# A change to a kernel

A Trainium2 kernel in raw Bass. Each change is traced through the code before it is run; then its result is given, and at the end why.

## The inputs

The reference program's inputs, by name, type and shape:

~~~text
L0_attn_x: float32 [2, 512, 256]
L0_attn_w_qkv: float32 [768, 256]
L0_attn_w_out: float32 [256, 256]
L0_ffn_Wg: float32 [16, 256]
L0_ffn_W1: float32 [16, 176, 256]
L0_ffn_W3: float32 [16, 176, 256]
L0_ffn_W2: float32 [16, 256, 176]
L0_ffn_Ws1: float32 [352, 256]
L0_ffn_Ws3: float32 [352, 256]
L0_ffn_Ws2: float32 [256, 352]
L0_c: float32 [2, 256]
L0_wmod: float32 [256, 1536]
L1_attn_Wq: float32 [256, 256]
L1_attn_bq: float32 [256]
L1_attn_Wk: float32 [16, 256]
L1_attn_bk: float32 [16]
L1_attn_Wv: float32 [16, 256]
L1_attn_bv: float32 [16]
L1_attn_Wo: float32 [256, 256]
L1_attn_bo: float32 [256]
L1_ffn_w12: float32 [8, 256, 256]
L1_ffn_w3: float32 [8, 256, 128]
L1_ffn_router_w: float32 [8, 256]
L1_ffn_expert_bias: float32 [8]
L1_ffn_sw1: float32 [1024, 256]
L1_ffn_sw2: float32 [1024, 256]
L1_ffn_sw3: float32 [256, 1024]
L1_c: float32 [2, 256]
L1_wmod: float32 [256, 1536]
~~~

## The kernel

This version passes the check below. Parts that the changes do not touch are left out, as marked.

~~~python
from contextlib import ExitStack
import numpy as np
import concourse.bass as bass
from concourse import mybir
F32 = mybir.dt.float32
F32R = mybir.dt.float32r
BF16 = mybir.dt.bfloat16
I32 = mybir.dt.int32
ACT = mybir.ActivationFunctionType
ALU = mybir.AluOpType
X = mybir.AxisListType.X
P = 128
B, S, D = 2, 512, 256
KC = D // P
NT = S // P
H, DH = 16, 16
UNITS = B * H
WIN = 64
KEYS0 = P + WIN
NEG = -2.0 ** 100
EPS = 1e-5
SCALE = DH ** -0.5
VW = 2 * DH
# ... lines 24 to 31 left out
SLOTS = 4
QUADS = UNITS // SLOTS
BQ = QUADS // B
WIDTH1 = [2 * P, 2 * P, 3 * P, 4 * P]
BANK1 = [(0, 0), (0, 2 * P), (1, 0), (2, 0)]
ORDER1 = [0, 1, 3, 2]
SPAN1 = sum((NT - kb) * P for kb in range(NT))
START1 = {kb: sum((NT - j) * P for j in ORDER1[:i]) for i, kb in enumerate(ORDER1)}
O_BANK = [[6, 7], [6, 6]]
Y0_BANK = [[4, 5], [7, 7]]
XT_BANK = [[(4, 5), (6, 7)], [(4, 5), (2, 3)], [(6, 7), (6, 7)], [(7, 0), (2, 3)]]
SPAN0 = NT * KEYS0
EXPERTS = [16, 8]
INTER = [176, 128]
SHARED = [352, 1024]
SHT = [-(-n // P) for n in SHARED]
TILES = [SHT[l] + EXPERTS[l] * INTER[l] // P for l in range(2)]
GR = 16
EG = P // GR
HALVES = [n // EG for n in EXPERTS]
TW = 2 * D + D
SELK = 32
TAIL = [3, 2]
EARLY = 3
EU = 2 * EARLY
CONSTS = 36
RSQRT_MAGIC = float(0x5F3759DF)
def build(nc, io, out):
    ctx = ExitStack()
    with ctx:
        def sb(name, shape, dt=F32):
            return ctx.enter_context(nc.sbuf_tensor(name, shape, dt))
        def sem(name):
            return ctx.enter_context(nc.semaphore(name))
        PS = ctx.enter_context(nc.psum_tensor("PS", [P, 8, 512], F32))
        q_scr = [nc.dram_tensor(f"q{l}_scr", [UNITS, ROWSM, S], F32, kind="Internal").ap() for l in range(2)]
        k0_scr = nc.dram_tensor("k0_scr", [UNITS, 2, DH, S], F32, kind="Internal").ap()
        k1_scr = nc.dram_tensor("k1_scr", [B, 2, DH, S], F32, kind="Internal").ap()
        x = sb("x", [P, B, NT, D])
        ident = sb("ident", [P, P])
        identB = sb("identB", [P, P], BF16)
# ... lines 73 to 80 stand in the diff
        tri = sb("tri", [P, 16, 16])
        ct = sb("ct", [P, 2, KC, B])
        sc = sb("sc", [P, 2, KC, B])
        wmod = [sb(f"wmod{l}", [P, KC, 6 * D]) for l in range(2)]
        modT = sb("modT", [P, 2, 8, B])
        gate = sb("gate", [P, 2, 2, B, D])
        w_raw = sb("w_raw", [P, KC, 3 * D])
        w_flat = w_raw[:, :, :].rearrange("p k n -> p (k n)").rearrange("p (c n) -> p c n", n=D)
        wqkv = [sb(f"wqkv_{n}", [P, KC, 3 * D], F32R) for n in ("hi", "lo")]
        wout = [[sb(f"wout{l}_{n}", [P, OC, D], F32R) for n in ("hi", "lo")] for l in range(2)]
        wq1 = [sb(f"wq1_{n}", [P, KC, D], F32R) for n in ("hi", "lo")]
        wkv1 = sb("wkv1", [P, KC, P + DH])
        wg = [sb(f"wg{l}", [P, KC, EXPERTS[l]]) for l in range(2)]
        bq = sb("bq", [P, KC])
        bqs = sb("bqs", [P, KC])
        bk = sb("bk", [P, 1])
        bv = sb("bv", [P, DH])
        bo = sb("bo", [P, D])
        ebias = sb("ebias", [P, EXPERTS[1]])
        stats = sb("stats", [P, B, NT, 6])
        mv = sb("mv", [P, B, NT, 2])
        ve = sb("ve", [P, B, NT])
        rs = sb("rs", [P, B, NT])
        nt_ = sb("nt", [P, B, NT])
        nm = sb("nm", [P, B, NT])
        xn = sb("xn", [P, NT, D])
        hF = sb("hF", [P, KC, B, S])
        wmodF = [w[:, :, :].rearrange("p k n -> p (k n)") for w in wmod]
        w_rawF = w_raw[:, :, :].rearrange("p k n -> p (k n)")
        hFF = hF[:, :, :, :].rearrange("p k b t -> p (k b t)")
        gsign = hFF[:, 0:2 * B * D]
        cmpA, cmpB = (w.rearrange("p (t a b) -> p t a b", a=16, b=16)
                      for w in (wmod[0][:, :, :].rearrange("p k n -> p (k n)")[:, 0:B * NT * 16 * 16],
                                hF[:, :, :, :].rearrange("p k b t -> p (k b t)")))
        hR = [sb(f"h_{n}", [P, KC, B, S], F32R) for n in ("hi", "lo")]
        qkR = [sb(f"qk_{n}", [P, 4, S], F32R) for n in ("hi", "lo")]
        q0F = hF[:, :, :, :].rearrange("p k b t -> p (k b) t")
        qF = w_raw[:, :, :].rearrange("p k n -> p (k n)").rearrange("p (m t) -> p m t", t=S)
        q1R = [qkR, [w[:, :, :].rearrange("p k n -> p (k n)").rearrange("p (m t) -> p m t", t=S) for w in wqkv]]
        qk = [sb(f"qk_slot{s}", [P, 2 * S + WIN], F32R) for s in range(SLOTS)]
        k1 = sb("k1", [P, B, S], F32R)
        q_masked = sb("q_masked", [P, SLOTS * S], F32R)
        qm = [q_masked[:, s * S:(s + 1) * S] for s in range(SLOTS)]
        V = sb("V", [P, NT, UNITS, DH])
        Vs = [sb(f"V_slot{s}", [P, NT, VW]) for s in range(2 * SLOTS)]
        V1 = sb("V1", [P, NT, B, VW])
        nmx = sb("nmx", [P, UNITS * NT])
        mxT = [sb(f"mxT_{n}", [H * NT, B, P], F32R) for n in ("hi", "lo")]
        pr = [sb(f"pr{s}", [P, SPAN1]) for s in range(2)]
        probs = [[pr[0], pr[1], w_rawF[:, 0:SPAN0], w_rawF[:, SPAN0:], *(wmodF[0][:, i * SPAN0:(i + 1) * SPAN0] for i in range(SLOTS))],
# ... lines 131 to 133 left out
        o_parts = sb("o_parts", [P, 3, S])
        oF, oN = o_parts[:, 0, :], o_parts[:, 2, :]
        scb = oN.rearrange("p (n q) -> p n q", q=P)
        rden = sb("rden", [P, NT * VW // 8])
        oT = [[w[:, :, :, :].rearrange("p k b t -> p (k b t)").rearrange("p (c t) -> p c t", t=S) for w in hR],
              [w[:, :, :] for w in qkR]]
        mask_raw = pr[1][:, 0:3 * KEYS0 + 3 * P]
# ... lines 141 to 152 left out
        cT = sb("cT", [SELK, B, S], F32R)
# ... lines 154 to 159 left out
        csel_raw = pr[1][0:SELK, 3 * KEYS0 + 3 * P:3 * KEYS0 + 5 * P]
        gact = [pr[b][:, 0:S] for b in range(B)]
        gu = [pr[b][:, S:2 * S] for b in range(B)]
        hid = [xn[:, 2 * b:2 * b + 2, :].rearrange("p t d -> p (t d)") for b in range(B)]
        hidR = [[qkR[a][:, b, :] for a in range(2)] for b in range(B)]
        in_names = ["ct", "wmod0a", "wmod0b", "wmod1", "x0", "x1", "wqkv", "ident", "mask", "csel", "tri", "headmask", "wout0", "wq1",
# ... lines 166 to 174 left out
        sc_done = sem("sc_done")
        scb_done = sem("scb_done")
        mod_ps = sem("mod_ps")
        modT_taken = sem("modT_taken")
        gate_taken = sem("gate_taken")
        shifts1_taken = sem("shifts1_taken")
        stats_done = sem("stats_done")
        mv_done = sem("mv_done")
        rs_ready = sem("rs_ready")
        xn_ready = [sem(f"xn{b}_ready") for b in range(B)]
        xt_ready = sem("xt_ready")
        h_ready = [sem(f"h{b}_ready") for b in range(B)]
        hi_ready = sem("hi_ready")
        hl_ready = sem("hl_ready")
        proj = sem("proj")
        qhi = sem("qhi")
        qlo = sem("qlo")
        v_taken = sem("v_taken")
        v1_taken = sem("v1_taken")
        q0F_ready = sem("q0F_ready")
        qF_ready = sem("qF_ready")
        scr0_written = [sem(f"scr0_written{m}") for m in range(4)]
        scr1_written = sem("scr1_written")
        k1_loaded = sem("k1_loaded")
        y_ps = sem("y_ps")
        y_gated = sem("y_gated")
        x_new = sem("x_new")
        lg_ps = sem("lg_ps")
        z_ready = sem("z_ready")
        ez_ready = sem("ez_ready")
        cp_ready = sem("cp_ready")
        cT_ps = sem("cT_ps")
        cT_ready = sem("cT_ready")
        cB_ps = sem("cB_ps")
        cB_ready = sem("cB_ready")
        out_written = sem("out_written")
        at = []
# ... lines 212 to 218 stand in the diff
                "w0", "w1", "hi_w", "split", "g", "u", "silu", "gu", "hid", "hi", "lo", "w2",
                "early_hid", "early_lo")})
        ORDER0 = ((0, 1, 2, 3), (0, 2, 1, 3))
        LOOPS = [(TILES[l] - TAIL[l]) // 2 for l in range(2)]
        SPANS = [[(2, LOOPS[0])], [(2, SHT[1] // 2), (SHT[1] // 2, LOOPS[1])]]
        ORDER1Q = (2, 0, 1)
        BANKS1 = ((1, 6, 0, 4), (7, 6, 6, 7))
        PROJECTED1 = ((0, 2), (0, 3), (0, 0), (0, 1), (1, 2), (1, 0), (1, 1), (1, 3))
        def apart(l, i):
            return isinstance(i, int) and (2 <= i < 4 or i > TILES[l] - TAIL[l])
        def weights(l, i, s):
            return fwE[i % 2] if apart(l, i) else fwR[s]
        def tail(l):
            n, first = TAIL[l], TILES[l] - TAIL[l]
            return [(2 * first + k, k // n, first + k % n) for k in range(2 * n)]
        def routed(l, p, s):
            return 2 * p + s >= SHT[l]
        block = ctx.enter_context(nc.Block())
        def store_maxima(eng, l, b):
            for part, done in ((0, "mhi"), (1, "mlo")):
                eng.wait_ge(at[l][done], b + 1)
                eng.dma_start(q_scr[l][b * H:(b + 1) * H, ROWS + part, :].rearrange("u (t q) -> u t q", q=P),
                              mxT[part][:, b, :].bitcast(F32)).then_inc(at[l][f"mw{b}"], 16)
        @block.sync
        def _(sp):
            def load(name, dst, src):
                sp.dma_start(dst, src).then_inc(loaded[name], 16)
            load("ct", ct[:, :, :, :], io["ct"])
            for b in range(B):
                load(f"x{b}", x[:, b, :, :], io["x"][b * S:(b + 1) * S, :].rearrange("(t p) d -> p t d", p=P))
            w0 = io["wmod0"].rearrange("(k p) n -> p k n", p=P)
            load("wmod0a", wmod[0][:, :, 0:2 * D], w0[:, :, 0:2 * D])
            load("ident", ident[:, :], io["ident"])
            load("wqkv", w_raw[:, :, :], io["wqkv"].rearrange("k p n -> p k n"))
            load("wmod0b", wmod[0][:, :, 2 * D:], w0[:, :, 2 * D:])
            load("mask", mask_raw, io["mask"])
            load("csel", csel_raw, io["csel"])
# ... lines 256 to 266 left out
            for n, (name, w) in enumerate((("wout0", OC), ("wq1", KC), ("wout1", OC))):
# ... lines 268 to 283 left out
            for b in range(B):
# ... lines 285 to 287 left out
                for i, m in enumerate(ORDER0[b]):
# ... lines 289 to 298 left out
            def load_keys_major(l, u):
                s = u % SLOTS
                if u >= SLOTS:
                    sp.wait_ge(at[l]["st"], u - 3)
                sp.dma_start(qk[s][0:ROWSM, 0:S].bitcast(F32), q_scr[l][u, :, :]).then_inc(at[l][f"qk{s}"], 16)
                if l == 0:
                    rows = k0_scr[u, :, :, :].rearrange("r d t -> (r d) t")
                    for half in range(2):
                        sp.dma_start(qk[s][half * ROWS // 2:(half + 1) * ROWS // 2, S + WIN:].bitcast(F32), rows)\
                            .then_inc(at[l][f"qk{s}"], 16)
            def load_attention(l):
                for b in range(B):
                    sp.wait_ge(at[l][f"mw{b}"], 16 * 2)
# ... lines 312 to 332 left out
            for b in range(B):
                for r in range(2):
                    sp.dma_start(k1[32 * r:32 * r + 32, b, :].bitcast(F32),
# ... lines 336 to 340 left out
            sp.wait_ge(at[0]["st"], UNITS)
            load_attention(1)
            load_ffn_rest(1)
            for b in range(B):
                for i in range(2):
                    sp.wait_ge(x_new, 2 * B * 3 + 2 * b + i + 1)
                    rows = slice(b * S + i * S // 2, b * S + (i + 1) * S // 2)
# ... lines 348 to 351 left out
        def _(pool):
# ... lines 353 to 357 left out
            for tile in [cparts[:, :, :, :], V1[:, :, :, :], zeroR[:, :].bitcast(F32), k1[:, :, :].bitcast(F32), zeroB[:, :]] \
                    + [t[:, :].bitcast(F32) for t in qk] + [t[:, :, :] for t in Vs]:
                nc.gpsimd.memset(tile, 0.0).then_inc(consts, 1)
            pool.wait_ge(loaded["ident"], 16)
            nc.gpsimd.tensor_copy(identB[:, :], ident[:, :]).then_inc(consts, 1)
            pool.wait_ge(loaded["mask"], 16)
            for to, (start, end) in ((0, (0, 2)), (2, (1, 3)), (4, (2, 5))):
                nc.gpsimd.tensor_copy(maskB[:, to * KEYS0:(to + end - start) * KEYS0],
                                      mask_raw[:, start * KEYS0:end * KEYS0]).then_inc(consts, 1)
            pool.wait_ge(loaded["csel"], 16)
            nc.gpsimd.tensor_copy(cselR[:, :, :].rearrange("p h q -> p (h q)"), csel_raw).then_inc(consts, 1)
            pool.wait_ge(consts, CONSTS - 14)
            for tile in [V1[:, :, :, DH:DH + 1]] + [t[:, :, DH:DH + 1] for t in Vs]:
                nc.gpsimd.memset(tile, 1.0).then_inc(consts, 1)
            for i, rows in enumerate([k1[ROWS:ROWSM, :, :]] + [t[ROWS:ROWSM, S + WIN:] for t in qk]):
                pool.wait_ge(consts, CONSTS - 5 + i)
                nc.gpsimd.memset(rows.bitcast(F32), 1.0).then_inc(consts, 1)
            pool.wait_ge(consts, CONSTS)
            for name, pair, raw in (("wout0", wout[0], w_flat[:, 0:OC, :]), ("wq1", wq1, w_flat[:, 0:KC, :]),
                                    ("wout1", wout[1], w_flat[:, 0:OC, :])):
                pool.wait_ge(loaded[name], 16)
                then(nc.gpsimd.tensor_copy(pair[0][:, :, :], raw))
                nc.gpsimd.tensor_tensor(pair[1][:, :, :], raw, pair[0][:, :, :].bitcast(F32), ALU.subtract)\
                    .then_inc(split, 1)
            def ge(s, value):
                if not (isinstance(value, int) and value <= 0):
                    pool.wait_ge(s, value)
            def take_values(g):
                if g >= 2:
                    pool.wait_ge(at[0]["o"], g - 1)
                for s in range(SLOTS):
                    nc.gpsimd.tensor_tensor(Vs[SLOTS * (g % 2) + s][:, :, 0:DH], V[:, :, SLOTS * g + s, :],
                                            zeroR[:, 0:NT * DH].bitcast(F32).rearrange("p (t d) -> p t d", d=DH), ALU.add)\
                        .then_inc(at[0]["vs"], 1)
            def out_low(l, g):
                pool.wait_ge(at[l]["oh"], g + 1)
                b, c = g // BQ, g % BQ
                nc.gpsimd.tensor_tensor(oT[b][1][:, c, :], oN, oT[b][0][:, c, :].bitcast(F32), ALU.subtract)\
                    .then_inc(at[l]["ol"], 1)
            def attention(l):
# ... lines 398 to 410 stand in the diff
                    pool.wait_ge(f[f"w{s}"], 16)
                    pool.wait_ge(f["hi_w"], i + 1)
                else:
                    pool.wait_ge(f["hi_w"], i + 1)
                w = weights(l, i, s)
                nc.gpsimd.tensor_tensor(w[1], fw[s][:, :], w[0].bitcast(F32), ALU.subtract)\
                    .then_inc(f["split"], 1)
            def early_unit(l, u, b):
                f = ff[l]
                pool.wait_ge(f["hi"], u + 1)
                nc.gpsimd.tensor_tensor(hidR[b][1], hid[b], hidR[b][0].bitcast(F32), ALU.subtract)\
                    .then_inc(f["early_lo"], 1)
            for l in range(2):
                attention(l)
                for u in range(EU):
                    early_unit(l, u, u % 2)
                    if u == EARLY - 1:
                        weights_low(l, EARLY, EARLY % 2)
                with pool.Fori(2, LOOPS[l]) as p:
                    for s in range(2):
                        weights_low(l, 2 * p + s, s)
                for i in range(2 * LOOPS[l], TILES[l]):
                    weights_low(l, i, i % 2)
        @block.tensor
        def _(pe):
            def ge(s, value):
                if not (isinstance(value, int) and value <= 0):
                    pe.wait_ge(s, value)
            PASSES = ((0, 0), (0, 1), (1, 0))
            def product(dst, left, right, chunks, **flags):
                n, total = 0, chunks * len(PASSES)
                for c in range(chunks):
                    for a, b in PASSES:
                        ins = nc.tensor.matmul(dst, left(a, c), right(b, c), start=n == 0, stop=n == total - 1)
                        n += 1
                return ins
            def shifts(l, j, bank):
                col = (0, 1, 3, 4)[j // 2] * D + (j % 2) * P
                for k in range(KC):
                    ins = nc.tensor.matmul(PS[:, bank, (l * 8 + j) * B:(l * 8 + j + 1) * B], wmod[l][:, k, col:col + P],
# ... lines 451 to 468 left out
            def gates(l, which=(0, 1)):
# ... lines 470 to 473 left out
                for g in which:
                    for b in range(B):
                        col = (2, 5)[g] * D
                        for k in range(KC):
                            ins = nc.tensor.matmul(PS[:, GATE_BANK[l][g], b * D:(b + 1) * D],
                                                   scb[:, k * B + b, :],
                                                   wmod[l][:, k, col:col + D], start=k == 0, stop=k == KC - 1)
                if 1 in which:
                    ins.then_inc(mod_ps, 1)
            def norm_transposes(n, batches=range(B)):
                for b in batches:
# ... lines 485 to 491 left out
                    if n == 3 and b == 0:
                        pe.wait_ge(at[1]["p"], UNITS - 1)
# ... lines 494 to 502 left out
            def project0(b, m):
# ... lines 504 to 510 left out
                bank = BANK0[b][m]
                if m < 4:
                    product(PS[:, bank, :], lambda a, c: wqkv[a][:, c, m * P:(m + 1) * P],
                            lambda a, c: hR[a][:, c, b, :], KC).then_inc(proj, 1)
                    return
                for j in range(2):
                    t = 2 * (m - 4) + j
                    ins = product(PS[:, bank, j * D:(j + 1) * D], lambda a, c: hR[a][:, c, b, t * P:(t + 1) * P],
                                  lambda a, c: wqkv[a][:, c, 2 * D:3 * D], KC)
                ins.then_inc(proj, 1)
            def project1(b, m):
# ... lines 522 to 529 left out
                elif b and m != 1:
                    pe.wait_ge(qF_ready, {2: 3, 0: 3, 3: 5}[m])
                elif b:
                    pe.wait_ge(qF_ready, 4)
                bank = BANKS1[b][m]
                if m < 2:
                    ins = product(PS[:, bank, :], lambda a, c: wq1[a][:, c, m * P:(m + 1) * P],
                                  lambda a, c: hR[a][:, c, b, :], KC)
                elif m == 2:
                    for c in range(KC):
                        ins = nc.tensor.matmul(PS[:, bank, :], wkv1[:, c, 0:P], hF[:, c, b, :],
                                               start=c == 0, stop=c == KC - 1)
                else:
                    for t in range(NT):
                        for c in range(KC):
                            ins = nc.tensor.matmul(PS[:, bank, t * DH:(t + 1) * DH], hF[:, c, b, t * P:(t + 1) * P],
                                                   wkv1[:, c, P:], start=c == 0, stop=c == KC - 1)
                ins.then_inc(proj, 1)
            def filler(count, bank):
                for _ in range(count):
                    nc.tensor.matmul(PS[:, bank, :], zeroB[:, :], maskB[:, 0:S], start=True, stop=True)
            def scores(l, g, s, b):
                a = at[l]
                u = 4 * g + s
                ge(a["qm"], u + 1)
                if l == 0:
                    k = qkR[0][:, bass.ds(2 + (g - BQ * b) // 2, 1), :].rearrange("p m t -> p (m t)")
                    for t in range(NT):
                        bank, col = 2 * (s % 2) + t // 2, (t % 2) * KEYS0
                        if t % 2 == 0:
                            ge(a["mxd"], 2 * (u - 2) + t // 2 + 1)
                            nc.tensor.matmul(PS[:, bank, 0:2 * KEYS0], identB[:, :], mask0[t // 2], start=True, stop=True)
                        before = WIN * (t > 0)
                        ins = nc.tensor.matmul(PS[:, bank, col + WIN - before:col + KEYS0], qm[s][:, t * P:(t + 1) * P],
                                               k[:, t * P - before:(t + 1) * P], start=False, stop=True,
                                               skip_group_check=True)
                        if t % 2:
                            ins.then_inc(a["s"], 1)
                    return
                ge(a["mxd"], 3 * (u - 1))
                first = 3 * (s % 2)
                def products(qt):
                    bank, col = BANK1[qt]
                    nc.tensor.matmul(PS[:, first + bank, col:col + WIDTH1[qt]], qm[s][:, qt * P:(qt + 1) * P],
                                     q1R[b][0][:, 2, 0:WIDTH1[qt]], start=col == 0, stop=True, skip_group_check=col > 0)
# ... lines 575 to 581 stand in the diff
                masked(1).then_inc(a["s"], 1)
                products(2)
                products(3)
                masked(2).then_inc(a["s"], 1)
                masked(3).then_inc(a["s"], 1)
            def max_rows(l, b):
                a = at[l]
                pe.wait_ge(a["mxd"], (2, 3)[l] * H * (b + 1))
                if b:
                    pe.wait_ge(a["mlo"], 1)
                nc.tensor.transpose(PS[0:H * NT, MAX_BANK[l], 0:P], nmx[:, b * H * NT:(b + 1) * H * NT], ident[:, :])\
                    .then_inc(a["mt"], 1)
            def local_maxima(beside):
                pe.wait_ge(consts, CONSTS)
                pe.wait_ge(qlo, 4)
                for b in range(B):
                    if b:
                        pe.wait_ge(v_taken, 2)
                        filler(8, 4)
                    pe.wait_ge(qhi, (4, 6)[b])
                    for s in range(SLOTS):
                        scores(0, BQ * b, s, b)
                        for work in beside[b][s]:
                            work()
                    if b:
                        max_rows(0, 0)
                        pe.wait_ge(qhi, 4 * B)
                    with pe.Fori(BQ * b + 1, BQ * (b + 1)) as g:
                        for s in range(SLOTS):
                            scores(0, g, s, b)
                max_rows(0, 1)
            def causal_maxima():
                later = {1: (0, 1), 3: (1, 2), 5: (1, 0), 7: (1, 1), 9: (1, 3)}
                project1(0, 2)
                pe.wait_ge(y_gated, 2 * B * 2)
                project1(0, 3)
                project1(0, 0)
# ... lines 619 to 622 left out
                for i in range(H):
                    if i == 1:
                        pe.wait_ge(v1_taken, 1)
                    elif i == 8:
                        pe.wait_ge(qhi, 4 * B + 3)
                    scores(1, i // SLOTS, i % SLOTS, 0)
                    if i in later:
                        project1(*later[i])
                pe.wait_ge(qhi, 4 * B + 6)
                pe.wait_ge(v1_taken, 2)
                for s in range(SLOTS):
                    scores(1, BQ, s, 1)
                    if s % 2:
                        gates(1, (s // 2,))
                pe.wait_ge(gate_taken, 4)
                max_rows(1, 0)
                with pe.Fori(BQ + 1, 2 * BQ) as g:
                    for s in range(SLOTS):
                        scores(1, g, s, 1)
                filler(7, 7)
                max_rows(1, 1)
            def keys_major(l, u):
                a = at[l]
                s, b = u % SLOTS, u // H
                pe.wait_ge(a[f"qk{s}"], (48, 16)[l] * (u // SLOTS + 1))
                if u >= 2:
                    pe.wait_ge(a["p"], u - 1)
                if l == 0:
                    for kb in range(NT):
                        bank, col = 2 * (s % 2) + kb // 2, (kb % 2) * KEYS0
                        if kb % 2 == 0:
                            nc.tensor.matmul(PS[:, bank, 0:2 * KEYS0], identB[:, :], mask0T, start=True, stop=True)
                        ins = nc.tensor.matmul(PS[:, bank, col:col + KEYS0], qk[s][:, S + WIN + kb * P:S + WIN + (kb + 1) * P],
                                               qk[s][:, kb * P:kb * P + KEYS0], start=False, stop=True,
                                               skip_group_check=True)
                    ins.then_inc(a["st"], 1)
                    return
                first = 3 * (s % 2)
# ... lines 661 to 681 stand in the diff
                        if l == 0:
                            col, n = kb * KEYS0, min(KEYS0, S - kb * P)
                            v = Vs[slot][:, kb, :]
                        else:
                            col, n = START1[kb], S - kb * P
                            v = V1[:, kb, g // BQ, :]
                        ins = nc.tensor.matmul(PS[s * VW:(s + 1) * VW, O_BANK[l][g % 2], kb * P:kb * P + n], v,
                                               probs[l][slot][:, col:col + n],
                                               start=kb == 0, stop=kb == NT - 1, skip_group_check=True,
                                               tile_position=(0, s * VW))
                if blocks[-1] == NT - 1:
                    ins.then_inc(a["o"], 1)
            def project_out(l, b, chunks, first, tiles=range(NT)):
                for t in tiles:
                    bank = Y1_BANK + t // 2 if b else Y0_BANK[l][t // 2]
                    dst = PS[:, bank, (t % 2) * D:(t % 2 + 1) * D]
                    for c in chunks:
                        for i, (a, w) in enumerate(PASSES):
                            start = first and c == chunks[0] and i == 0
                            ins = nc.tensor.matmul(dst, oT[b][a][:, c, t * P:(t + 1) * P], wout[l][w][:, c, :],
                                                   start=start, stop=c == OC - 1 and i == len(PASSES) - 1,
                                                   skip_group_check=not first)
                    if t % 2 and chunks[-1] == OC - 1:
                        ins.then_inc(y_ps, 1)
            def values_pass(l):
                if l == 0:
                    shifts_rest0()
                    gates(0)
                else:
                    filler(10, 7)
                for s in range(2):
                    keys_major(l, s)
                pe.wait_ge(at[l]["mlo"], B)
                if l == 0:
                    pe.wait_ge(gate_taken, 2)
                for s in range(2, SLOTS):
                    keys_major(l, s)
                for g in range(1, QUADS):
                    keys_major(l, SLOTS * g)
                    keys_major(l, SLOTS * g + 1)
                    values(l, g - 1, (0,))
                    keys_major(l, SLOTS * g + 2)
# ... lines 724 to 727 left out
                    keys_major(l, SLOTS * g + 3)
                    if g == BQ + 1:
                        pe.wait_ge(split, (1, 3)[l])
                        pe.wait_ge(at[l]["ol"], BQ)
# ... lines 732 to 741 left out
            def out_projection(l):
                zero(Y1_BANK, Y1_BANK + 1)
                pe.wait_ge(at[l]["ol"], QUADS - 1)
                project_out(l, 1, range(OC - 1), False)
                pe.wait_ge(at[l]["ol"], QUADS)
                project_out(l, 1, range(OC - 1, OC), False)
            def logits(l, b):
                E = EXPERTS[l]
# ... lines 750 to 772 left out
            def zero(*banks):
                for bank in banks:
                    nc.tensor.matmul(PS[:, bank, :], zeroB[:, :], maskB[:, 0:S], start=True, stop=True)
            def ffn(l):
                f = ff[l]
                n = 2 * l + 1
                def down(u, b, w):
# ... lines 780 to 783 left out
                    for t in range(NT):
                        for i, (a, v) in enumerate(PASSES):
                            ins = nc.tensor.matmul(PS[:, 2 * b + t // 2, (t % 2) * D:(t % 2 + 1) * D],
                                                   hidR[u % 2 if isinstance(u, int) else b][a][:, t * P:(t + 1) * P],
                                                   w[v][:, 2 * D:], start=False, stop=True, skip_group_check=True)
                    ins.then_inc(f["w2"], 1)
                def up(u, b, w, tile, halves=(0, 1)):
                    ge(f["split"], tile + 1)
                    for i in halves:
                        if i == 0:
                            ge(f["silu"], u)
                        elif isinstance(u, int) and u <= EU:
# ... lines 796 to 867 left out
        def _(act):
# ... lines 869 to 905 left out
            def mask_q(l, b, g, s):
                a = at[l]
# ... lines 908 to 913 left out
            def mask_first(l, b):
                act.wait_ge(qhi, 4 * b + 2)
                act.wait_ge(loaded["headmask"], 16)
                for s in range(SLOTS):
                    mask_q(l, b, BQ * b, s)
            def mask_rest(l, b):
                with act.Fori(BQ * b + 1, BQ * (b + 1)) as g:
                    for s in range(SLOTS):
                        mask_q(l, b, g, s)
            def max_high(l, b):
                a = at[l]
# ... lines 925 to 946 left out
            act.wait_ge(at[0]["s"], 2 * H)
# ... lines 948 to 959 left out
            def exponentials(l, u):
                a = at[l]
                g, h, slot = u // SLOTS, u % 2, u % (2 * SLOTS)
                if g >= 2 and u % SLOTS == 0:
                    act.wait_ge(a["o"], g - 1)
                act.wait_ge(a["st"], u + 1)
                if l == 0:
                    nc.scalar.activation(
                        probs[l][slot][:, 0:SPAN0].rearrange("p (a k) -> p a k", k=2 * KEYS0),
                        PS[:, 2 * h:2 * h + 2, 0:2 * KEYS0], ACT.Exp)\
# ... lines 970 to 972 left out
                nc.scalar.activation(probs[l][slot][:, 0:SPAN1], flat[:, 0:SPAN1], ACT.Exp).then_inc(a["p"], 1)
            def attention(l):
# ... lines 975 to 977 left out
                for u in range(UNITS):
                    exponentials(l, u)
                    if u in (2 * SLOTS - 1, 3 * SLOTS - 1, 7 * SLOTS - 2):
                        i = u // SLOTS - 1 if u < 4 * SLOTS else 2
# ... lines 982 to 990 left out
            def weights_high(l, p, s):
# ... lines 992 to 998 left out
                elif isinstance(i, int) and i == 3:
                    act.wait_ge(y_ps, 4 * l + 4)
                elif isinstance(i, int) and i == 4:
                    act.wait_ge(f["w2"], EARLY + 1)
                elif not apart(l, i):
# ... lines 1004 to 1016 left out
            def ffn(l):
# ... lines 1018 to 1083 left out
                first = units[0][2]
                pair(LOOPS[l] - 1, True, None, first + 1)
                for u, b, i in units[:-1]:
                    unit(u, u % 2, True)
                    if u == units[0][0] and TAIL[l] > 2:
                        weights_high(l, (first + 2) // 2, (first + 2) % 2)
# ... lines 1090 to 1107 left out
            def take_q1(b, m):
# ... lines 1109 to 1112 left out
                bank = BANKS1[b][m]
                bias, scale = (bqs[:, m:m + 1], SCALE) if m < KC else (bk[:, :], 1.0)
                nc.scalar.activation(qF[:, m, :], PS[:, bank, :], ACT.Identity, bias=bias, scale=scale).then_inc(qF_ready, 1)
# ... lines 1116 to 1120 left out
            later = {5: (0, 1), 7: (1, 2), 9: (1, 0), 11: (1, 1)}
            for i in range(H):
                if i in (0, 8):
                    act.wait_ge(qhi, 4 * B + (2 if i == 0 else 3))
                mask_q(1, 0, i // SLOTS, i % SLOTS)
                if i == 1:
                    modulate(2, 1)
                elif i == 2:
                    h_high(2, 1)
                elif i in later:
                    take_q1(*later[i])
            act.wait_ge(qhi, 4 * B + 6)
            for s in range(SLOTS):
# ... lines 1134 to 1140 left out
        def _(dve):
# ... lines 1142 to 1151 left out
            def spread_silu(l):
                nc.vector.tensor_copy(scb[:, :, :], sc[:, l, :, :].rearrange("p k b -> p (k b)").unsqueeze(2)
                                      .to_broadcast([P, KC * B, P])).then_inc(scb_done, 1)
# ... lines 1155 to 1228 left out
            def maxima(l, g, s):
                a = at[l]
                u = 4 * g + s
                h = s % 2
                if l == 0:
                    for i in range(2):
                        ge(a["s"], 2 * u + i + 1)
                        nc.vector.tensor_reduce(nmx[:, bass.ds(NT * u + 2 * i, 2)],
                                                PS[:, 2 * h + i, 0:2 * KEYS0].rearrange("p (t k) -> p t k", k=KEYS0),
                                                X, ALU.max, negate=True).then_inc(a["mxd"], 1)
                    return
                for bank, qt, k, w in ((0, 0, 2, 2 * P), (1, 2, 1, 3 * P), (2, 3, 1, 4 * P)):
                    ge(a["s"], 3 * u + bank + 1)
                    nc.vector.tensor_reduce(nmx[:, bass.ds(NT * u + qt, k)],
                                            PS[:, 3 * h + bank, 0:k * w].rearrange("p (t k) -> p t k", k=w),
                                            X, ALU.max, negate=True).then_inc(a["mxd"], 1)
            def max_low(l, b):
                a = at[l]
# ... lines 1247 to 1249 left out
            def outputs(l, g):
                a = at[l]
                blocks = oF.rearrange("p (j c) -> p j c", c=VW)
# ... lines 1253 to 1255 left out
                nc.vector.reciprocal(rden[:, :], blocks[:, :, DH]).then_inc(a["rd"], 1)
                dve.wait_ge(a["rd"], g + 1)
                tt(blocks[:, :, 0:DH], blocks[:, :, 0:DH], rden[:, :].unsqueeze(2).to_broadcast([P, NT * VW // 8, DH]),
                   ALU.mult).then_inc(a["on"], 1)
                dve.wait_ge(a["on"], g + 1)
                ge(a["ol"], g)
                nc.vector.transpose(oN, oF).then_inc(a["od"], 1)
                dve.wait_ge(a["od"], g + 1)
                if l:
                    nc.vector.memset(oN[:, 0:1], 0.0).then_inc(a["oz"], 1)
                    dve.wait_ge(a["oz"], g + 1)
                nc.vector.tensor_copy(oT[g // BQ][0][:, g % BQ, :], oN).then_inc(a["oh"], 1)
            def maxima_first(l, b):
                for s in range(SLOTS):
                    maxima(l, BQ * b, s)
            def maxima_rest(l, b):
                with dve.Fori(BQ * b + 1, BQ * (b + 1)) as g:
                    for s in range(SLOTS):
# ... lines 1274 to 1280 left out
            for i, m in enumerate(ORDER0[1]):
# ... lines 1282 to 1292 left out
            def gate_and_add(l, which, b, i, bank):
                k = 2 * B * (2 * l + which) + 2 * b + i
                y = PS[:, bank, :].rearrange("p (t d) -> p t d", d=D)
                tmp = ytmp[1 - b if which else b][:, 2 * i:2 * i + 2, :]
                tt(tmp, y, gate[:, l, which, b, :].unsqueeze(1).to_broadcast([P, 2, D]), ALU.mult).then_inc(y_gated, 1)
# ... lines 1298 to 1304 left out
            def add_output_bias():
                dve.wait_ge(loaded["bo"], 16)
                gated_bias = ytmp[0][:, 0:B, :]
                then(tt(gated_bias, gate[:, 1, 0, :, :], bo[:, :].unsqueeze(1).to_broadcast([P, B, D]), ALU.mult))
                for b in range(B):
                    ins = tt(x[:, b, :, :], x[:, b, :, :], gated_bias[:, b, :].unsqueeze(1).to_broadcast([P, NT, D]), ALU.add)
                then(ins)
            def attention_outputs(l):
# ... lines 1313 to 1329 left out
                first = gate_and_add(l, 0, 1, 0, Y1_BANK)
                dve.wait_ge(y_ps, 4 * l + 4)
                last = gate_and_add(l, 0, 1, 1, Y1_BANK + 1)
                first()
# ... lines 1334 to 1345 left out
            def ranks(values, k, m, tril, chosen=None):
                A, Bv = cmpA[:, :, 0:m, 0:m], cmpB[:, :, 0:m, 0:m]
                shape = [P, B * NT, m, m]
                own = values.unsqueeze(3).to_broadcast(shape)
                other = values.unsqueeze(2).to_broadcast(shape)
                tt(A, other, own, ALU.is_gt)
                then(tt(Bv, other, own, ALU.is_equal))
                then(tt(Bv, Bv, tril[:, 0:m, 0:m].unsqueeze(1).to_broadcast(shape), ALU.mult))
# ... lines 1354 to 1364 left out
            def router0():
                E, G, T = EXPERTS[0], 4, B * NT
                dve.wait_ge(lg_ps, 1)
                raw = PS[:, LOGIT_BANK, 0:T * E].rearrange("p (t e) -> p t e", e=E)
                then(nc.vector.tensor_reduce(r4[0][:, :], raw, X, ALU.max))
                tt(lg[:, :, :], raw, r4[0][:, :].unsqueeze(2).to_broadcast([P, T, E]), ALU.subtract).then_inc(z_ready, 1)
# ... lines 1371 to 1373 left out
                then(tt(prob[:, :, :], ez[:, :, :], r4[1][:, :].unsqueeze(2).to_broadcast([P, T, E]), ALU.mult))
                then(nc.vector.tensor_reduce(gs[:, :, :], prob[:, :, :].rearrange("p t (g e) -> p t g e", e=E // G), X, ALU.max))
                ranks(gs[:, :, :], 2, G, tri, gs[:, :, :])
                spread = gs[:, :, :].rearrange("p t g -> p (t g)").unsqueeze(2).to_broadcast([P, T * G, E // G])
# ... lines 1378 to 1380 left out
                for t in range(T):
                    ins = nc.vector.max(top[:, t, :], masked[:, t, :])
                then(ins)
                for t in range(T):
# ... lines 1385 to 1389 left out
                shape = [P, T, E, 4]
                then(tt(hits, iota[:, :].unsqueeze(1).unsqueeze(3).to_broadcast(shape),
                        top[:, :, 0:4].unsqueeze(2).to_broadcast(shape), ALU.is_equal))
# ... lines 1393 to 1397 left out
            def router1():
                E, T = EXPERTS[1], B * NT
# ... lines 1400 to 1402 left out
                then(tt(masked[:, :, 0:E], s, ebias[:, :].unsqueeze(1).to_broadcast([P, T, E]), ALU.add))
# ... lines 1404 to 1409 left out
                then(tt(masked[:, :, 0:E], prob[:, :, 0:E], r4[0][:, :].unsqueeze(2).to_broadcast([P, T, E]), ALU.mult))
# ... lines 1411 to 1413 left out
            def ffn(l):
# ... lines 1415 to 1470 left out
                first = half_out(1, 0)
                last = half_out(1, 1)
                if l == 0:
                    first()
# ... lines 1475 to 1477 left out
                    normalise(2, 1)
            attention_outputs(0)
            router0()
            spread_silu(1)
            ffn(0)
            dve.wait_ge(loaded["bv"], 16)
            dve.wait_ge(consts, CONSTS)
            def q1_low(b, m):
                dve.wait_ge(qhi, 4 * B + 3 * b + ORDER1Q.index(m) + 1)
                tt(q1R[b][1][:, m, :], qF[:, m, :], q1R[b][0][:, m, :].bitcast(F32), ALU.subtract).then_inc(qlo, 1)
            def take_v1(b):
                dve.wait_ge(proj, 6 * B + PROJECTED1.index((b, 3)) + 1)
                tt(V1[:, :, b, 0:DH], PS[:, BANKS1[b][3], 0:NT * DH].rearrange("p (t d) -> p t d", d=DH),
                   bv[:, :].unsqueeze(1).to_broadcast([P, NT, DH]), ALU.add).then_inc(v1_taken, 1)
            q1_low(0, 2)
            take_v1(0)
            q1_low(0, 0)
            later = {2: lambda: h_low(2, 1), 6: lambda: q1_low(0, 1), 8: lambda: q1_low(1, 2), 10: lambda: q1_low(1, 0),
                     12: lambda: q1_low(1, 1), 13: lambda: take_v1(1)}
            for i in range(H):
                maxima(1, i // SLOTS, i % SLOTS)
                if i in later:
                    later[i]()
            maxima_first(1, 1)
            max_low(1, 0)
            maxima_rest(1, 1)
            max_low(1, 1)
            gate_steps(1)
            add_output_bias()
            attention_outputs(1)
            router1()
            ffn(1)
def shape_tables():
    q = np.arange(P)[:, None]
    c = np.arange(KEYS0)[None, :]
    band = (c >= q) & (c <= q + WIN)
    later = np.where(band, 0.0, NEG)
# ... lines 1515 to 1521 stand in the diff
    expert = np.arange(2)[None, :, None] * EG + np.arange(P)[None, None, :] // GR
    csel = ((k == expert) | (k == 16 + expert)).astype(np.float32).reshape(SELK, 2 * P)
    return {"ident": np.eye(P, dtype=np.float32), "mask": mask, "tri": np.ascontiguousarray(tri),
            "headmask": headmask, "csel": csel}
def chunked_T(w):
    return np.ascontiguousarray(w.T.reshape(KC, P, w.shape[0]))
def by_output_rows(w):
    w = np.pad(w.T.reshape(H, DH, D), ((0, 0), (0, VW - DH), (0, 0)))
    return np.ascontiguousarray(w.reshape(OC, P, D))
def ffn_tiles(l, routed, shared):
    tiles = []
    for r, sh in zip(routed, shared):
        sh = np.pad(sh, ((0, SHT[l] * P - sh.shape[0]), (0, 0)))
        r = r.reshape(HALVES[l], EG, INTER[l] // GR, GR, D).transpose(2, 0, 1, 3, 4).reshape(-1, D)
        tiles.append(np.concatenate([sh, r], 0).reshape(TILES[l], P, D))
    up = [w.transpose(0, 2, 1).reshape(TILES[l], KC, P, P).transpose(0, 2, 1, 3).reshape(TILES[l], P, D) for w in tiles[:2]]
    return np.ascontiguousarray(np.concatenate(up + [tiles[2]], 2))
def kernel(**inputs):
    import concourse.bacc as bacc
    from concourse.bass_utils import run_bass_kernel_spmd as run
    i = {k: np.asarray(v) for k, v in inputs.items()}
    tables = shape_tables()
    arrays = {
        "x": i["L0_attn_x"].reshape(B * S, D),
        "ct": np.ascontiguousarray(np.stack([i[f"L{l}_c"] for l in range(2)], 0).transpose(2, 0, 1)
                                   .reshape(KC, P, 2, B).transpose(1, 2, 0, 3)),
        "wmod0": i["L0_wmod"], "wmod1": i["L1_wmod"],
        "wqkv": chunked_T(i["L0_attn_w_qkv"]), "wout0": by_output_rows(i["L0_attn_w_out"]),
        "wq1": chunked_T(i["L1_attn_Wq"]),
        "wkv1": chunked_T(np.concatenate([np.tile(i["L1_attn_Wk"], (P // DH, 1)), i["L1_attn_Wv"]], 0)),
        "wout1": by_output_rows(i["L1_attn_Wo"]),
        "wg0": chunked_T(i["L0_ffn_Wg"]), "wg1": chunked_T(i["L1_ffn_router_w"]),
        "bq": np.ascontiguousarray(i["L1_attn_bq"].reshape(KC, P).T), "bk": np.tile(i["L1_attn_bk"], P // DH).reshape(P, 1),
        "bv": i["L1_attn_bv"], "bo": i["L1_attn_bo"], "ebias": i["L1_ffn_expert_bias"],
        "ffn0": ffn_tiles(0, [i["L0_ffn_W1"], i["L0_ffn_W3"], i["L0_ffn_W2"].transpose(0, 2, 1)],
                          [i["L0_ffn_Ws1"], i["L0_ffn_Ws3"], i["L0_ffn_Ws2"].T]),
        "ffn1": ffn_tiles(1, [i["L1_ffn_w12"][:, :INTER[1]], i["L1_ffn_w12"][:, INTER[1]:], i["L1_ffn_w3"].transpose(0, 2, 1)],
                          [i["L1_ffn_sw1"], i["L1_ffn_sw2"], i["L1_ffn_sw3"].T]),
    }
    arrays.update(tables)
    arrays = {k: np.ascontiguousarray(v) for k, v in arrays.items()}
    nc = bacc.Bacc("TRN2", target_bir_lowering=False, num_devices=1)
    io = {k: nc.dram_tensor(f"in_{k}", v.shape, F32, kind="ExternalInput").ap() for k, v in arrays.items()}
    out = nc.dram_tensor("out", (B * S, D), F32, kind="ExternalOutput").ap()
    build(nc, io, out)
    r = run(nc, [{f"in_{k}": v for k, v in arrays.items()}], core_ids=[0])
    return r.results[0]["out"].reshape(B, S, D)
~~~

## The check

Each version is built for the chip and then run in the instruction-level simulator with its race detector on. The run must end, and the outputs must be finite and agree with the reference within bounds. A version can fail by a data race, a semaphore race, a deadlock, NaN or inf, wrong values, a read of memory that it has not written, or a refusal by the build. The simulator fills memory that was never written with NaN and refuses most reads of bytes that still belong to an earlier tile. The race detector takes semaphore waits and drains, with what follows from them, as order. Queue order serves between TensorE's matmuls and transposes, except in the row-tile case below; on another engine it does not order a compute instruction's write after an earlier compute instruction's read, whatever the distance. It also counts as data races, when nothing orders them, two engines on one PSUM bank and 32-partition quadrant, reads included; two matmuls from different row tiles of one tiling mode into one bank and quadrant; and two Pool instructions in which different Q7 cores both read or both write the same 16 partitions, the cores being counted from each operand's start partition. A wait on an engine's compute instruction covers its earlier compute instructions. Most reads of SBUF or PSUM bytes last written under another tensor's name are refused, padding included.

## Change 1, to the kernel above

~~~diff
--- before.py
+++ after.py
@@ -73,8 +73,8 @@
         maskB = sb("maskB", [P, 5 * KEYS0 + 3 * P], BF16)
         mask0 = [maskB[:, 0:2 * KEYS0], maskB[:, KEYS0:3 * KEYS0]]
         mask0T = maskB[:, 3 * KEYS0:5 * KEYS0]
-        mask1 = maskB[:, 5 * KEYS0:5 * KEYS0 + 2 * P]
-        mask1T = maskB[:, 5 * KEYS0 + 2 * P:]
+        mask1 = maskB[:, 5 * KEYS0:5 * KEYS0 + P]
+        mask1_first = maskB[:, 5 * KEYS0 + P:]
         headmask = sb("headmask", [P, H])
         zeroR = sb("zeroR", [P, P], F32R)
         zeroB = sb("zeroB", [P, P], BF16)
@@ -212,7 +212,7 @@
         for l in range(2):
             at.append({n: sem(f"at{l}_{n}") for n in (
                 "qk0", "qk1", "qk2", "qk3", "qm", "s", "mxd", "mt", "mhi", "mlo", "mw0", "mw1", "st", "p", "vs", "o", "oe",
-                "rd", "on", "od", "oz", "oh", "ol")})
+                "rd", "on", "od", "oz", "oh", "ol", "sel")})
         ff = []
         for l in range(2):
             ff.append({n: sem(f"ff{l}_{n}") for n in (
@@ -398,13 +398,26 @@
                 if l == 0:
                     pool.wait_ge(v_taken, 2 * B)
                     take_values(0)
+                else:
+                    for u in range(SLOTS):
+                        clear_above(u)
                 for g in range(QUADS):
                     if l == 0 and g + 1 < QUADS:
                         take_values(g + 1)
+                    elif l:
+                        for u in range(SLOTS * (g + 1), min(SLOTS * (g + 2), UNITS)):
+                            clear_above(u)
                     out_low(l, g)
                     if g in (2, 3, QUADS - 2):
                         i = min(g - 2, 2)
                         weights_low(l, i, i % 2)
+            def clear_above(u):
+                pool.wait_ge(at[1]["p"], u + 1)
+                tile = probs[1][u % (2 * SLOTS)]
+                for n, blocks in enumerate((tile[:, 0:2 * S].rearrange("p (k q) -> p k q", q=S)[:, :, 0:P],
+                                            tile[:, 2 * S - P:2 * S + P].rearrange("p (k q) -> p k q", q=P))):
+                    ins = nc.gpsimd.affine_select(blocks, blocks, [[0, 2], [1, P]], ALU.is_gt, 0.0, 0, -1)
+                ins.then_inc(at[1]["sel"], 1)
             def weights_low(l, i, s):
                 f = ff[l]
                 if isinstance(i, int) and i < 2:
@@ -575,7 +588,7 @@
                 def masked(qt):
                     bank, col = BANK1[qt]
                     return nc.tensor.matmul(PS[:, first + bank, col + qt * P:col + WIDTH1[qt]], identB[:, :],
-                                            mask1[:, 0:WIDTH1[qt] - qt * P], start=False, stop=True, skip_group_check=True)
+                                            mask1 if qt else mask1_first, start=False, stop=True, skip_group_check=True)
                 products(0)
                 products(1)
                 masked(0)
@@ -661,21 +674,18 @@
                 for kb in (0, 1, 2, 3):
                     n = (NT - kb) * P
                     bank, col = first + START1[kb] // S, START1[kb] % S
-                    nc.tensor.matmul(PS[:, bank, col:col + n], k1[:, b, kb * P:(kb + 1) * P], qk[s][:, kb * P:S],
+                    ins = nc.tensor.matmul(PS[:, bank, col:col + n], k1[:, b, kb * P:(kb + 1) * P], qk[s][:, kb * P:S],
                                      start=col == 0, stop=True, skip_group_check=col > 0)
-                for bank in (0, 2):
-                    nc.tensor.matmul(PS[:, first + bank, 0:P], identB[:, :], mask1T, start=False, stop=True,
-                                     skip_group_check=True)
-                both = PS[:, first + 1, :].rearrange("p (k q) -> p k q", q=P)[:, 0:NT:NT - 1, :]
-                nc.tensor.matmul(both, identB[:, :], mask1T.unsqueeze(1).to_broadcast([P, 2, P]), start=False, stop=True,
-                                 skip_group_check=True).then_inc(a["st"], 1)
+                ins.then_inc(a["st"], 1)
             def values(l, g, blocks):
                 a = at[l]
                 if blocks[0] == 0:
                     ge(a["oe"], g - (1, 0)[l])
                     if l == 0:
                         pe.wait_ge(a["vs"], SLOTS * (g + 1))
-                    pe.wait_ge(a["p"], SLOTS * (g + 1))
+                        pe.wait_ge(a["p"], SLOTS * (g + 1))
+                    else:
+                        pe.wait_ge(a["sel"], SLOTS * (g + 1))
                 for kb in blocks:
                     for s in range(SLOTS):
                         slot = SLOTS * (g % 2) + s
@@ -1515,7 +1525,9 @@
     first = np.where(band & (c >= WIN), 0.0, NEG)
     causal = np.where(np.arange(P)[None, :] < q, 0.0, NEG)
     bandT = np.where((c >= q) & (c <= q + WIN), 0.0, NEG)
-    mask = np.concatenate([first, later, bandT, causal, np.full((P, P), NEG), causal.T], 1).astype(np.float32)
+    own = causal.copy()
+    own[0, 0] = 0.0
+    mask = np.concatenate([first, later, bandT, causal, own, np.full((P, P), NEG)], 1).astype(np.float32)
     headmask = (q // DH == np.arange(H)[None, :] % (P // DH)).astype(np.float32)
     tri = np.broadcast_to(np.tril(np.ones((16, 16)), -1), (P, 16, 16)).astype(np.float32)
     k = np.arange(SELK)[:, None, None]
~~~

### Trace

**Step 1. The hunks in order.**
- `maskB` views: `mask1` narrows to P columns at 5·KEYS0, and `mask1_first` takes the next 2P. `mask1T` goes.
- `at`: a semaphore `sel` per layer.
- Pool `attention`: for l = 1, `clear_above(u)` runs two `affine_select` per unit, in place on `probs[1][u % 8]`, then increments `sel`.
- Layer-1 `masked(qt)`: picks `mask1` or `mask1_first`.
- Layer-1 `keys_major`: three mask matmuls go, and `st` moves to the last product.
- `values`: for l = 1 it waits on `sel` in place of `p`.
- Host table: `causal, own, full NEG` replaces `causal, full NEG, causal.T`.

**Step 2. Do the mask columns line up?** KEYS0 = 192. The third copy takes `mask_raw[2*192:5*192]`, 576 columns, which is bandT (192) and three tables of 128. It lands at maskB column 768, so the tables start at 960 = 5·KEYS0: causal, then own, then NEG. `WIDTH1[qt] - qt*P` is 256, 128, 128, 128. `mask1_first` has 256 columns and `mask1` has 128, so source and destination widths agree. The table total stays 3·KEYS0 + 3P, and `csel_raw` still begins after it.

**Step 3. What does the maxima pass now give?** `causal` permits key < query strictly, so its row 0 is all NEG. `own[0, 0] = 0.0` lets query 0 see key 0. Its maximum becomes the finite score s00 rather than about -2^100. Without that, the now unmasked keys-major score plus 2^100 would overflow the exponential. Queries 1 and up have the same permitted keys as before.

**Step 4. Are the PSUM writes in `keys_major` still whole?** START1 is 0→0, 1→512, 3→896, 2→1024. Key blocks 0, 1 and 2 open banks first+0, first+1 and first+2 at column 0 with `start`. Block 3 goes to bank first+1, columns 384 to 511, without `start`. Block 1's start cleared that bank's bits and wrote only columns 0 to 383, so block 3 overwrites. The Trainium skill's PSUM page states this rule and says that matmuls complete in program order, so `st` on block 3 covers the four. All 1280 columns that `flat[:,0:SPAN1]` reads are written.

**Step 5. Are the right triangles cleared?** The first view is columns 0:1024 as two rows of 512, first 128 of each: columns 0 and 512, the diagonals of blocks 0 and 1. The second is columns 896:1152 as two rows of 128: columns 896 and 1024, the diagonals of blocks 3 and 2. With pattern `[[0, 2], [1, P]]`, base 0 and multiplier -1, the tested value is q − key; `is_gt` keeps q > key and writes 0.0 elsewhere. That is the triangle `causal.T` had. The operands are SBUF, where Pool may work. Both selects start at partition 0, so each Q7 core keeps its own 16 partitions.

**Step 6. Is every probability access ordered?** Pool waits `p >= u + 1` before touching unit u. PE waits `sel >= SLOTS*(g+1)`: 4 for g = 0, 16 for g = 3, 32 for g = 7. Pool increments once per unit on the second select, and a wait covers the engine's earlier instructions. The dropped `p` wait follows through Pool. On reuse, ACT's `act.wait_ge(a["o"], g - 1)` means that PE finished group g−2, which itself followed that group's selects. Unit 8 thus cannot overwrite slot 0 before its select and matmuls are done.

**Step 7. Can Pool and PE wait in a ring?** Before its loop Pool clears units 0 to 3; in trip g it clears group g+1, then calls `out_low(g)`.
- g = 0: units 4 to 7 need `p` 8. PE issues `keys_major(4)`, `keys_major(5)`, then values of group 0, which needs `sel` 4, already given.
- g = 3: units 16 to 19 need `keys_major(19)`, behind values of group 3, which needs `sel` 16 from trip 2. `out_low(2)` is already past.
- g = 7: the range is `range(32, 32)`, empty, and only `out_low` remains.

`weights_low` at g = 2, 3 and 6 sits after clears needing `p` of 16, 20 and 32. ACT's printed trigger units 7, 11 and 26 come earlier. PE's wait `ol >= BQ` at g = 5 needs trip 3 only. The printed lines show no ring.

**Step 8. Can the unmasked exponentials overflow?** Query 1's maximum is over key 0 only, while its column is exponentiated against keys 0 to 127. Overflow needs a score gap above about 88. The inputs are normalised and SCALE is 1/4, so that is unlikely, though no line bounds it.

**Step 9. What happens to query 0's denominator?** In block 0, column 0, q − key = −key, which is never greater than 0. Every one of the 128 entries becomes 0.0, even the key-0 entry that `own` made exp(0). Query 0 occurs in no other key block: block 1 starts at query 128. The `values` matmul for kb = 0 therefore writes exactly 0 in column 0, on the row of V1's ones and on the value rows.

Formerly, adding NEG and the 2^100 maximum cancelled for that column, so its exponentials were positive and the denominator nonzero.

**Step 10. Does a line guard the zero?** DVE runs `nc.vector.reciprocal(rden[:, :], blocks[:, :, DH])`. `rden` has 16 columns, one per 32 queries; query 0 is j = 0 at the first partition of each 32-partition group. The operand is 0, so the result is inf. Next, `blocks[:, :, 0:DH]` is multiplied by `rden`: 0 × inf is NaN, in `oF`, for all heads.

Lines 1253 to 1255, which fill `oF`, are left out, but the printed reciprocal has no added constant or clamp. After the transpose, `nc.vector.memset(oN[:, 0:1], 0.0)` wipes query 0's column. The NaN therefore does not reach `oT` or the output, yet inf stands in `rden` and NaN in `oF` and in `oN` before the memset. The check counts NaN or inf on the way.

**Step 11. Remaining places.** `clear_above` is defined before `attention(l)` is called, so the closure resolves. Two semaphores are added; the total of the 256 cannot be formed because declarations are left out. `out_low` and the final output projection keep their `ol` waits.

**Step 12. Weighing.** The ordering and layout of the new select look sound. The fault is arithmetic and occurs on every schedule: the strict select empties query 0's column, and layer 1's first `outputs` call divides by zero. The late memset would give finite final values, so a pass is possible only if intermediates are not examined. The forecast is inf from the reciprocal, followed by NaN from the product.

Verdict before the run: it produces NaN or inf (chance of passing: 17 in 100).

### Result

The version produced NaN or inf.

~~~text
NonfiniteError: rden has 64 nonfinite elements, 0.1953125%
~~~

## Trying a fix

Steps 9 and 10 found it. The 64 of 32768 elements are the four inf of `rden`, query 0 on partitions 0, 32, 64 and 96, each broadcast over DH = 16. The select must leave query 0's column alone; a clamp would leave `own` without use.

~~~diff
--- before.py
+++ after.py
@@ -415,7 +415,7 @@
                 pool.wait_ge(at[1]["p"], u + 1)
                 tile = probs[1][u % (2 * SLOTS)]
-                for n, blocks in enumerate((tile[:, 0:2 * S].rearrange("p (k q) -> p k q", q=S)[:, :, 0:P],
-                                            tile[:, 2 * S - P:2 * S + P].rearrange("p (k q) -> p k q", q=P))):
-                    ins = nc.gpsimd.affine_select(blocks, blocks, [[0, 2], [1, P]], ALU.is_gt, 0.0, 0, -1)
+                for start, skip in ((0, 1), (S, 0), (2 * S - P, 0), (2 * S, 0)):
+                    block = tile[:, start + skip:start + P]
+                    ins = nc.gpsimd.affine_select(block, block, [[1, P - skip]], ALU.is_gt, 0.0, skip, -1)
                 ins.then_inc(at[1]["sel"], 1)
             def weights_low(l, i, s):
~~~

Column 0 keeps its positive exponentials, key 0 giving about 1, so the reciprocal is finite and the memset still discards query 0. Base 1 keeps the tested value at query minus key from column 1 on. The four selects touch disjoint columns from partition 0, with `sel` still once per unit. The risks are the two-dimensional select form, an overflow of an unmasked exponential in a later group, and a race that the first error hid; all look small. Chance of passing: 83 in 100.

The patched version passed the check.

The pass confirms that a nonzero denominator for query 0 clears the message, and no later fault shows in the simulator; the patched version was not run on a chip. It cures the fault. It gives up clearing query 0's column in block 0, where all 128 exponentials stay and only the later memset discards the result. "a clamp would leave `own` without use" is false: `own` would still make query 0's maximum the finite s00. "The select must leave query 0's column alone" is too strict: keeping only the key 0 entry, about 1, would also make the denominator finite and nonzero.

## Why change 1 failed

The rule is that a strict select keeps no entry for the first query, so the one row without an earlier key needs an exception, or its sum must be guarded against zero. It comes from the test `ALU.is_gt` with base 0. Before the change `mask1T` was added ahead of the exponential and the maximum subtracted, so query 0's column could not become all zeros.

On a chip (not run) the output would likely be unharmed: `nc.vector.memset(oN[:, 0:1], 0.0)` overwrites query 0 before `oT` is written. The checker objects to the intermediate.

The trace in hindsight. Steps 9 and 10 decided it, and they hold. One slip stands in step 11: it gives `out_low` an `ol` wait, but `out_low` waits on `oh` and increments `ol`; of the two places that it names, the output projection is the one that waits on `ol`, and nothing in the verdict turns on it. Recounted: `sel` 4, 16 and 32; `START1` 0, 512, 896, 1024; 1280 columns; mask start 960. The result settles step 12's doubt whether intermediates are examined: `rden` itself is named. It settles nothing about the NaN in `oF`, since the message names only `rden`. Step 8's overflow rests on a guess about the inputs; the patched version has the same unmasked exponentials, and its pass shows no overflow for these inputs. Step 10 worked around the left-out lines that fill `oF`, and step 11 could not total the semaphores.

To carry over. When an additive mask is replaced by a select that writes zeros after the exponential, check that every query whose sum the later reciprocal reads keeps at least one nonzero entry, or that the sum is guarded against zero. A memset that wipes the result afterwards does not keep the intermediate finite.
